# A change to a kernel

A Trainium2 kernel in Tile for eight cores. Each change is traced through the code before it is run; then its result is given, and at the end why.

## The inputs

From the reference program:

~~~python
kernel_name = 'mk_xattn_ffn_d1_seqx_r4_b780c4'
~~~

The reference program's inputs, by name, type and shape, before any split over the cores:

~~~text
x: bfloat16 [1, 2048, 256]
ctx_1024: bfloat16 [1, 1601, 256]
L0_xattn_Wq: bfloat16 [256, 256]
L0_xattn_bq: bfloat16 [256]
L0_xattn_Wk: bfloat16 [256, 256]
L0_xattn_bk: bfloat16 [256]
L0_xattn_Wv: bfloat16 [256, 256]
L0_xattn_bv: bfloat16 [256]
L0_xattn_Wo: bfloat16 [256, 256]
L0_xattn_bo: bfloat16 [256]
L0_ffn_w1: bfloat16 [1024, 256]
L0_ffn_b1: bfloat16 [1024]
L0_ffn_w2: bfloat16 [256, 1024]
L0_ffn_b2: bfloat16 [256]
~~~

## The kernel

This version passes the check below.

~~~python
import concourse.bass as bass
from concourse import mybir
from concourse.kernels.custom_comms.operand import get_peer_info
from concourse.libnrt import PhysicalAddress, logical_to_physical_core_id
from concourse.masks import make_identity
A = mybir.ActivationFunctionType
O = mybir.AluOpType
X = mybir.AxisListType.X
f32 = mybir.dt.float32
bf = mybir.dt.bfloat16
i32 = mybir.dt.int32
f16 = mybir.dt.float16
PSUM = bass.MemoryType.PSUM
S = 1601
NB = 13
NCH = 32
LAST = S - 12 * 128
MAGIC = 1536.0
BIG = 2.0**80
EPS = 1e-5
FLOOR1 = 256e-5 * EPS
FLOOR2 = 1e-5 * EPS**0.5
GROUPS = [list(range(8))]
def input_shard_spec():
    ax = ("core_a", "core_b", "hbm")
    return {
        "x": (None, ax, None),
        "L0_ffn_w1": (ax, None),
        "L0_ffn_w2": (None, ax),
    }
def kernel(tc, ins, outs):
    nc = tc.nc
    x, ctx = ins["x"], ins["ctx_1024"]
    wq, wk, wv, wo = (ins["L0_xattn_W" + c] for c in "qkvo")
    bq, bv, bo = (ins["L0_xattn_b" + c] for c in "qvo")
    w1, b1, w2, b2 = (ins["L0_ffn_" + n] for n in ("w1", "b1", "w2", "b2"))
    out = outs[0]
    with tc.sbuf_pool(name="sb", bufs=1) as p:
        def T(shape, dt, name):
            return p.tile(shape, dt, name=name)
        xs = T([128, 2, 256], bf, "xs")
        nc.sync.dma_start(out=xs[:], in_=x[0].rearrange("(p t) d -> p t d", t=2))
        brow = T([1, 3, 256], bf, "brow")
        wq_s = T([128, 2, 256], bf, "wq_s")
        wk_s = T([128, 2, 256], bf, "wk_s")
        nc.sync.dma_start(out=wq_s[:], in_=wq[:, :].rearrange("(k p) d -> p k d", p=128))
        nc.sync.dma_start(out=wk_s[:], in_=wk[:, :].rearrange("(k p) d -> p k d", p=128))
        cx = T([128, NB, 256], bf, "cx")
        for c in range(3):
            nc.sync.dma_start(
                out=cx[:, 4 * c : 4 * c + 4, :],
                in_=ctx[0, 512 * c : 512 * c + 512, :].rearrange("(j p) d -> p j d", p=128),
            )
            if c == 0:
                nc.sync.dma_start(out=brow[:, 0, :], in_=bq[None, :])
        nc.sync.dma_start(out=cx[:LAST, 12, :], in_=ctx[0, 1536:S, :])
        w1s = T([128, 256], bf, "w1s")
        w2s = T([128, 2, 128], bf, "w2s")
        nc.sync.dma_start(out=w1s[:], in_=w1[:, :])
        nc.sync.dma_start(out=w2s[:], in_=w2[:, :].rearrange("(k p) f -> p k f", p=128))
        wo_s = T([128, 2, 256], bf, "wo_s")
        wv_s = T([128, 2, 256], bf, "wv_s")
        nc.sync.dma_start(out=wo_s[:], in_=wo[:, :].rearrange("(k p) d -> p k d", p=128))
        nc.sync.dma_start(out=wv_s[:], in_=wv[:, :].rearrange("(k p) d -> p k d", p=128))
        nc.sync.dma_start(out=brow[:, 1, :], in_=bv[None, :])
        nc.sync.dma_start(out=brow[:, 2, :], in_=bo[None, :])
        b1r = T([128, 1024], bf, "b1r")
        nc.sync.dma_start(out=b1r[:], in_=b1[None, :].to_broadcast([128, 1024]))
        b2b = T([128, 256], bf, "b2b")
        G = nc.gpsimd
        idb = T([128, 128], bf, "idb")
        make_identity(nc, idb[:])
        warm = T([128, 512], bf, "warm")
        nc.vector.addr_align(256, offset=206, max_nops=0)
        nc.vector.memset(warm[:], 0.0)
        tiny = T([128, 1], f32, "tiny")
        nc.scalar.activation(out=tiny[:], in_=warm[:, 0:1], func=A.Exp)
        mhalf = T([128, 2], f32, "mhalf")
        nc.vector.memset(mhalf[:], -0.5)
        magic = T([128, 1], f32, "magic")
        nc.vector.memset(magic[:], MAGIC)
        phalf = T([128, 1], f32, "phalf")
        nc.vector.memset(phalf[:], 0.5)
        mone = T([128, 1], f32, "mone")
        nc.vector.memset(mone[:], -1.0)
        nmagic = T([128, 1], f32, "nmagic")
        nc.vector.memset(nmagic[:], -MAGIC)
        onesb = T([128, 128], bf, "onesb")
        nc.vector.memset(onesb[:], 1.0)
        onesf = T([128, 128], f32, "onesf")
        nc.vector.memset(onesf[:], 1.0)
        idh = T([128, 128], f16, "idh")
        nbig = T([128, 128], bf, "nbig")
        ctxT = [T([128, 2, 512 if c < 3 else LAST], bf, f"ctxT{c}") for c in range(4)]
        xnT = [T([128, 2, 128], bf, f"xnT{t}") for t in range(2)]
        wqk = T([128, 2, 256], bf, "wqk")
        qb = T([128, 2], f32, "qb")
        qT = [T([128, 2, 128], bf, f"qT{t}") for t in range(2)]
        part = T([128, 2], f32, "part")
        junk = T([128, 256], f32, "junk")
        tot = T([128, 2], f32, "tot")
        totg = T([128, 8, 2], f32, "totg")
        wraw = T([128, 512], bf, "wraw")
        bcol = T([128, 4], bf, "bcol")
        woT = T([128, 2, 256], bf, "woT")
        wvo = T([128, 2, 256], bf, "wvo")
        bsum = T([128, 256], f32, "bsum")
        slot = T([128, 512], bf, "slot")
        every = T([128, 8, 512], bf, "every")
        xn = [T([128, 256], bf, f"xn{t}") for t in range(2)]
        rs = [T([128, 1], f32, f"rs{t}") for t in range(2)]
        mv = [T([128, 2], f32, f"mv{t}") for t in range(2)]
        P = [[T([128, 512 if c < 3 else LAST], bf, f"P{t}{c}") for c in range(4)] for t in range(2)]
        E = [T([128, 512 if c < 3 else LAST], f32, f"E{c}") for c in range(4)]
        MK = [T([128, 512 if c < 3 else LAST], bf, f"MK{c}") for c in range(4)]
        M8 = [T([128, 32], f32, f"M8{t}") for t in range(2)]
        NM = [T([128, 1], f32, f"NM{t}") for t in range(2)]
        FL = T([128, NCH], bf, "FL")
        FI = T([1, 4], i32, "FI")
        FX = T([128, 2], bf, "FX")
        cand = [T([128, NCH, 8], f32, f"cand{t}") for t in range(2)]
        cand2 = T([128, NCH * 8], f32, "cand2")
        rsum = [T([128, 4], f32, f"rsum{t}") for t in range(2)]
        res = [T([128, 7, 256], bf, f"res{t}") for t in range(2)]
        wk1 = T([128, S], f32, "wk1")
        wk2 = T([128, S], f32, "wk2")
        wkp = T([128, S], bf, "wkp")
        cnt = T([128, 1], f32, "cnt")
        pp_cm = tc.psum_pool(name="ps", bufs=1)
        pp = pp_cm.__enter__()
        def B(tag, shape, dt):
            return pp.tile(shape, dt, name="p" + tag, tag=tag, bufs=1)
        ENG = {mybir.EngineType.PE, mybir.EngineType.Activation, mybir.EngineType.DVE, mybir.EngineType.Pool}
        with tc.manual_schedule(engines=ENG):
            pwarm = B("x", [128, 512], f32)
            def dummy(n):
                for i in range(n):
                    nc.tensor.matmul(pwarm[:], warm[:, 0:128], warm[:], start=True, stop=True)
            def lnstat(t):
                st = T([128, 6], f32, f"st{t}")
                nc.vector.bn_stats(out=st[:], in_=xs[:, t, :])
                nc.vector.bn_aggr(out=mv[t][:], in_=st[:])
                nc.vector.tensor_scalar(out=rs[t][:], in0=mv[t][:, 1:2], scalar1=EPS, scalar2=None, op0=O.add)
                G.tensor_tensor(out=rs[t][:], in0=rs[t][:], in1=mhalf[:, 0:1], op=O.pow)
            pcs = {}
            def ctx_t(c, half=None):
                if half is None:
                    pc = B(("a2", "x", "b1", "x")[c], [128, 2, 512], bf)
                    js, off = range(4 if c < 3 else 1), 0
                else:
                    pc = B(("a2", "a1")[half], [128, 2, 256], bf)
                    js, off = range(2 * half, 2 * half + 2), 256 * half
                for j in js:
                    rows = 128 if c < 3 else LAST
                    for k in range(2):
                        nc.tensor.transpose(
                            pc[:, k, j * 128 - off : j * 128 - off + rows],
                            cx[:rows, 4 * c + j, k * 128 : (k + 1) * 128],
                            idb[:rows, :rows],
                        )
                pcs[c, half] = pc
            def ctx_e(c, eng, half=None):
                w = 512 if c < 3 else LAST
                pc = pcs[c, half]
                d = slice(0, w) if half is None else slice(256 * half, 256 * half + 256)
                src = pc[:, :, :w] if half is None else pc[:]
                if eng == "v":
                    nc.vector.tensor_copy(out=ctxT[c][:, :, d], in_=src)
                else:
                    nc.scalar.activation(out=ctxT[c][:, :, d], in_=src, func=A.Copy)
            def xn_(t):
                nc.vector.tensor_scalar(
                    out=xn[t][:], in0=xs[:, t, :], scalar1=mv[t][:, 0:1], scalar2=rs[t][:],
                    op0=O.subtract, op1=O.mult,
                )
            pxt, pqs = {}, {}
            def xn_t(t):
                pxt[t] = B("b2", [128, 2, 128], bf)
                for k in range(2):
                    nc.tensor.transpose(pxt[t][:, k, :], xn[t][:, k * 128 : (k + 1) * 128], idb[:])
            def proj(t):
                for j in range(2):
                    pq = pqs[t, j] = B(("b0", "r" if t == 0 else "x")[j], [128, 128], f32)
                    for k in range(2):
                        nc.tensor.matmul(
                            pq[:], wqk[:, k, j * 128 : (j + 1) * 128], xnT[t][:, k, :], start=k == 0, stop=k == 1
                        )
            def qt(t, engs):
                for j in range(2):
                    if engs[j] == "v":
                        nc.vector.tensor_scalar(
                            out=qT[t][:, j, :], in0=pqs[t, j][:], scalar1=1.0 / 16, scalar2=qb[:, j : j + 1],
                            op0=O.mult, op1=O.add,
                        )
                    else:
                        nc.scalar.activation(
                            out=qT[t][:, j, :], in_=pqs[t, j][:], func=A.Identity, scale=1.0 / 16,
                            bias=qb[:, j : j + 1],
                        )
            SC = [[None] * 4, [None] * 4]
            def score(t, c):
                w = 512 if c < 3 else LAST
                if c < 3:
                    tl = B("ab"[t] + str(c), [128, 512], f32)
                    SC[t][c] = tl[:, :]
                else:
                    SC[t][c] = R[:, 65 * t : 65 * t + 65]
                parts = [slice(0, 256), slice(256, 512)] if (t, c) == (0, 0) else [slice(0, w)]
                for i, d in enumerate(parts):
                    for k in range(2):
                        nc.tensor.matmul(
                            SC[t][c][:, d], qT[t][:, k, :], ctxT[c][:, k, d], start=k == 0 and i == 0, stop=k == 1,
                            skip_group_check=True,
                        )
            def scan_steps(t, c):
                n = 10 if c < 3 else 2
                w = 512 if c < 3 else LAST
                for i in range(n):
                    lo, hi = w * i // n, w * (i + 1) // n
                    nc.vector.max(out=cand[t][:, 10 * c + i, :], in_=SC[t][c][:, lo:hi])
                    yield
            def scan(t, c):
                for _ in scan_steps(t, c):
                    pass
            def top32(t):
                m8 = M8[t]
                src = cand[t][:].rearrange("p a b -> p (a b)")
                nc.vector.max(out=m8[:, 0:8], in_=src)
                yield
                for r in range(3):
                    nc.vector.match_replace(
                        out=cand2[:], in_to_replace=m8[:, 8 * r : 8 * r + 8], in_values=src, imm_value=-3.0e38
                    )
                    yield
                    src = cand2[:]
                    nc.vector.max(out=m8[:, 8 * r + 8 : 8 * r + 16], in_=src)
                    if r < 2:
                        yield
            def hidden(t):
                nc.vector.tensor_scalar(
                    out=FL[:], in0=cand[t][:, :, 7], scalar1=M8[t][:, 31:32], scalar2=None, op0=O.is_gt, op1=O.add,
                    accum_out=FX[:, t : t + 1],
                )
            dummy(4)
            dummy(2)
            lnstat(0)
            lnstat(1)
            G.tensor_scalar(out=nbig[:], in0=idb[:], scalar1=-BIG, scalar2=None, op0=O.mult)
            G.dma_start(out=b2b[:], in_=b2[None, :].to_broadcast([128, 256]))
            pw = B("r", [128, 2, 256], f32)
            for i in range(2):
                for o in range(2):
                    nc.tensor.matmul(
                        pw[:, i, :], wq_s[:, o, i * 128 : (i + 1) * 128], wk_s[:, o, :], start=o == 0, stop=o == 1
                    )
            nc.scalar.activation(out=wqk[:], in_=pw[:], func=A.Copy)
            xn_(0)
            pm = B("b1", [128, 512], f32)
            for i in range(2):
                nc.tensor.matmul(
                    pm[:, i : i + 1], brow[:, 0, i * 128 : (i + 1) * 128], onesb[0:1, 0:1], start=True, stop=True
                )
            nc.vector.tensor_copy(out=bcol[:, 0:2], in_=pm[:, 0:2])
            xn_t(0)
            nc.vector.tensor_copy(out=xnT[0][:], in_=pxt[0][:])
            for j in range(2):
                for o in range(2):
                    nc.tensor.matmul(
                        pm[:, 4 + j : 5 + j], wk_s[:, o, j * 128 : (j + 1) * 128], bcol[:, o : o + 1],
                        start=o == 0, stop=o == 1,
                    )
            nc.vector.tensor_scalar(out=qb[:], in0=pm[:, 4:6], scalar1=1.0 / 16, scalar2=None, op0=O.mult)
            ctx_t(0, 0)
            ctx_e(0, "v", 0)
            proj(0)
            ctx_t(0, 1)
            qt(0, "sv")
            ctx_e(0, "v", 1)
            xn_(1)
            ctx_t(1)
            ctx_e(1, "s")
            score(0, 0)
            ctx_t(2)
            xn_t(1)
            ctx_e(2, "s")
            scan(0, 0)
            score(0, 1)
            ctx_t(3)
            score(0, 2)
            nc.scalar.activation(out=xnT[1][:], in_=pxt[1][:], func=A.Copy)
            ctx_e(3, "s")
            proj(1)
            qt(1, "ss")
            R = B("r", [128, 512], f32)
            score(1, 3)
            score(0, 3)
            pt = B("x", [128, 512], bf)
            for k in range(2):
                nc.tensor.transpose(pt[:, k * 128 : k * 128 + 128], w1s[:, k * 128 : (k + 1) * 128], idb[:])
                nc.tensor.transpose(pt[:, 256 + k * 128 : 384 + k * 128], w2s[:, k, :], idb[:])
            nc.scalar.activation(out=junk[:], in_=w1s[:], func=A.Abs, accum_out=part[:, 0:1])
            nc.scalar.activation(out=junk[:], in_=w2s[:], func=A.Abs, accum_out=part[:, 1:2])
            nc.scalar.activation(out=wraw[:], in_=pt[:], func=A.Copy)
            scan(0, 1)
            scan(0, 2)
            scan(0, 3)
            scan_b = [scan_steps(1, c) for c in range(4)]
            next(scan_b[3])
            g_0 = top32(0)
            next(g_0)
            score(1, 0)
            pm = B("b2", [128, 512], f32)
            nc.tensor.matmul(pm[:, 0:2], onesf[:], part[:], start=True, stop=True)
            for i in range(2):
                nc.tensor.matmul(
                    pm[:, 2 + i : 3 + i], brow[:, 1, i * 128 : (i + 1) * 128], onesb[0:1, 0:1], start=True, stop=True
                )
            nc.scalar.activation(out=tot[:], in_=pm[:, 0:2], func=A.Copy)
            nc.scalar.activation(out=bcol[:, 2:4], in_=pm[:, 2:4], func=A.Copy)
            pt = B("x", [128, 2, 256], bf)
            for k in range(2):
                for c in range(2):
                    nc.tensor.transpose(
                        pt[:, k, c * 128 : c * 128 + 128], wo_s[:, c, k * 128 : (k + 1) * 128], idb[:]
                    )
            nc.scalar.activation(out=woT[:], in_=pt[:], func=A.Copy)
            nc.scalar.activation(out=NM[0][:], in_=M8[0][:, 0:1], func=A.Copy, scale=-1.0)
            score(1, 1)
            score(1, 2)
            pv = B("x", [128, 2, 256], f32)
            for k in range(2):
                for o in range(2):
                    nc.tensor.matmul(
                        pv[:, k, :], wv_s[:, o, k * 128 : (k + 1) * 128], woT[:, o, :], start=o == 0, stop=o == 1
                    )
            nc.scalar.activation(out=wvo[:], in_=pv[:], func=A.Copy)
            pb_ = R[:, 256:512]
            for o in range(2):
                nc.tensor.matmul(
                    pb_, bcol[:, 2 + o : 3 + o].to_broadcast([128, 128]), woT[:, o, :], start=False, stop=False,
                    skip_group_check=True,
                )
            nc.tensor.matmul(pb_, onesb[0:1, :], brow[:, 2, :], start=False, stop=True, skip_group_check=True)
            nc.scalar.activation(out=bsum[:], in_=pb_, func=A.Copy)
            def maskexp(t, cs):
                for c in cs:
                    nc.scalar.activation(out=MK[c][:], in_=SC[t][c], func=A.Relu, scale=-1.0, bias=M8[t][:, 31:32])
                    nc.tensor.matmul(SC[t][c], nbig[:], MK[c][:], start=False, stop=True, skip_group_check=True)
            def expsum(t, c):
                nc.scalar.activation(
                    out=P[t][c][:], in_=SC[t][c], func=A.Exp, bias=NM[t][:], accum_out=rsum[t][:, c : c + 1]
                )
            def keep_warm(n, bank="x"):
                pd = B(bank, [128, 512], f32)
                for i in range(n):
                    nc.tensor.matmul(pd[:], warm[:, 0:128], warm[:], start=True, stop=True)
            def one_scan():
                for g_ in scan_b:
                    try:
                        next(g_)
                        return True
                    except StopIteration:
                        pass
                return False
            def run(*gs):
                gs = list(gs)
                while gs:
                    for g_ in list(gs):
                        try:
                            next(g_)
                        except StopIteration:
                            gs.remove(g_)
            one_scan()
            for _ in g_0:
                one_scan()
            maskexp(0, range(4))
            while one_scan():
                pass
            Z = [[T([128, 1], f32, f"z{t}_{i}") for i in range(32)] for t in range(2)]
            def fill():
                hidden(0)
                yield
                nc.vector.tensor_copy(out=idh[:], in_=idb[:])
                yield
                nc.vector.tensor_reduce(out=Z[0][26][:], in_=rsum[0][:], axis=X, op=O.add)
                yield
                nc.vector.reciprocal(out=Z[0][27][:], in_=Z[0][26][:])
            def expe(c):
                nc.scalar.activation(out=E[c][:], in_=SC[1][c], func=A.Exp, bias=NM[1][:])
            g_t = top32(1)
            next(g_t)
            for c in range(4):
                expsum(0, c)
            nc.scalar.activation(out=NM[1][:], in_=M8[1][:, 0:1], func=A.Copy, scale=-1.0)
            run(g_t, fill())
            keep_warm(2)
            with tc.collective(replica_groups=GROUPS, shared_outs=[totg[:]], sems=1) as cc:
                inc = cc.remote_dma_broadcast_einops(totg[:], tot[:], remote_sem=cc.sems[0], repeat="R p f -> S p R f")
                cc.wait_inc(cc.sems[0], inc, acquire=[totg[:]])
            ws = T([128, 2], f32, "ws")
            ws4 = T([128, 4, 2], f32, "ws4")
            G.tensor_tensor(out=ws4[:], in0=totg[:, 0:4, :], in1=totg[:, 4:8, :], op=O.add)
            G.tensor_tensor(out=ws4[:, 0:2, :], in0=ws4[:, 0:2, :], in1=ws4[:, 2:4, :], op=O.add)
            G.tensor_tensor(out=ws[:], in0=ws4[:, 0, :], in1=ws4[:, 1, :], op=O.add)
            G.tensor_scalar(out=ws[:], in0=ws[:], scalar1=1.0 / 262144, scalar2=1e-5, op0=O.mult, op1=O.max)
            wsk = T([128, 1], f32, "wsk")
            G.tensor_scalar(out=wsk[:], in0=ws[:, 0:1], scalar1=1.0 / 256, scalar2=None, op0=O.mult)
            winv = T([128, 1], f32, "winv")
            idw = T([128, 128], f32, "idw")
            G.tensor_tensor(out=winv[:], in0=wsk[:], in1=mone[:], op=O.pow)
            hi = T([128, 2], f32, "hi")
            lo = T([128, 2], f32, "lo")
            G.tensor_scalar(out=hi[:], in0=ws[:], scalar1=0.5, scalar2=None, op0=O.mult)
            G.tensor_scalar(out=lo[:], in0=ws[:], scalar1=-0.5, scalar2=None, op0=O.mult)
            tn = T([128, 512], bf, "tn")
            xb = T([128, 2, 256], f32, "xb")
            for i in range(2):
                d = slice(256 * i, 256 * i + 256)
                G.tensor_scalar(out=slot[:, d], in0=wraw[:, d], scalar1=hi[:, i : i + 1], scalar2=None, op0=O.is_gt)
                G.tensor_scalar(out=tn[:, d], in0=wraw[:, d], scalar1=lo[:, i : i + 1], scalar2=None, op0=O.is_lt)
            G.tensor_tensor(out=slot[:, 0:512], in0=slot[:, 0:512], in1=tn[:], op=O.subtract)
            with tc.collective(replica_groups=GROUPS, shared_outs=[every[:]], sems=1) as cc:
                inc = cc.remote_dma_broadcast_einops(every[:], slot[:], remote_sem=cc.sems[0], repeat="R p f -> S p R f")
                G.tensor_scalar(out=idw[:], in0=idb[:], scalar1=winv[:], scalar2=None, op0=O.mult)
                for t in range(2):
                    G.tensor_tensor(out=xb[:, t, :], in0=xs[:, t, :], in1=bsum[:], op=O.add)
                cc.wait_inc(cc.sems[0], inc, acquire=[every[:]])
            w1T = every[:, :, 0:256].rearrange("p r (k f) -> p k r f", k=2)
            w2T = every[:, :, 256:512]
            ys = [T([128, 256], bf, f"y{t}") for t in range(2)]
            TG = [("a0", "a1", "a2", "x"), ("b0", "b1", "b2", "r")]
            PT = [T([128, NB, 128], bf, f"PT{t}") for t in range(2)]
            D = [{} for _ in range(2)]
            sqj = T([128, 256], bf, "sqj")
            x1s = [T([128, 256], f32, f"x1{t}") for t in range(2)]
            x1bs = [T([128, 256], f32, f"x1b{t}") for t in range(2)]
            cens = [T([128, 256], f32, f"cen{t}") for t in range(2)]
            q1s = [T([128, 256], f16, f"q1{t}") for t in range(2)]
            q1Ts = [T([128, 2, 128], bf, f"q1T{t}") for t in range(2)]
            dgs = [T([128, 128], bf, f"dg{t}") for t in range(2)]
            ges = [T([128, 1025], f32, f"ge{t}") for t in range(2)]
            for t in range(2):
                G.memset(ges[t][:, 1024:1025], FLOOR2)
            sqs = [T([128, 512], bf, f"sq{h}") for h in range(2)]
            q2s = [T([128, 1024], f16, f"q2{t}") for t in range(2)]
            q2Ts = [T([128, 8, 128], bf, f"q2T{t}") for t in range(2)]
            V = nc.vector
            def pt_t(t, c):
                if c < 3:
                    D[t]["pb", c] = B(TG[t][c], [128, 5, 128], bf)
                pb = D[t]["pb", min(c, 2)]
                if c < 3:
                    for j in range(4):
                        nc.tensor.transpose(pb[:, j, :], P[t][c][:, j * 128 : j * 128 + 128], idb[:])
                else:
                    pb = D[t]["pb", 3] = pb[:, 4, :] if t == 0 else B("r", [128, 128], bf)
                    nc.tensor.transpose(pb[:LAST, :], P[t][3][:], idb[:])
            def pt_e(t, c, engs):
                pb = D[t]["pb", c]
                prs = [(PT[t][:, 4 * c : 4 * c + 4, :], pb[:, 0:4, :])]
                if c == 2:
                    prs.append((PT[t][:LAST, 12, :], D[t]["pb", 3][:LAST, :]))
                for (o_, i_), eng in zip(prs, engs):
                    if eng == "v":
                        V.tensor_copy(out=o_, in_=i_)
                    else:
                        nc.scalar.activation(out=o_, in_=i_, func=A.Copy)
            uTs = [T([128, 2, 128], bf, f"uT{t}") for t in range(2)]
            def attn(t, c, pu=None, js=None):
                js = js or range(4 * c, 4 * c + 4 if c < 2 else NB)
                if pu is None and js[0] == 0:
                    D[t]["pu"] = B(TG[t][0], [128, 2, 128], f32)
                pu = D[t]["pu"] if pu is None else pu
                for j in js:
                    rows = 128 if j < 12 else LAST
                    for dk in range(2):
                        nc.tensor.matmul(
                            pu[:, dk, :], cx[:rows, j, dk * 128 : (dk + 1) * 128], PT[t][:rows, j, :],
                            start=j == 0 and dk == 0, stop=j == NB - 1 and dk == 1, skip_group_check=True,
                        )
            def ut(t, eng):
                if eng == "v":
                    V.tensor_copy(out=uTs[t][:], in_=D[t]["pu"][:])
                else:
                    nc.scalar.activation(out=uTs[t][:], in_=D[t]["pu"][:], func=A.Copy)
            vx = [T([128, 2, 256], bf, f"vx{i}") for i in range(2)]
            pvx = {}
            def vals(h):
                pb = pvx[h] = B(("x", "a1")[h], [128, 2, 256], f32)
                for i in range(2):
                    n = 256 * h + 128 * i
                    for k in range(2):
                        nc.tensor.matmul(
                            pb[:, i, :], ctxT[2][:, k, n : n + 128], wvo[:, k, :], start=k == 0, stop=k == 1
                        )
            def vals_e(h):
                nc.scalar.activation(out=vx[h][:], in_=pvx[h][:], func=A.Copy)
            def attn_v(js):
                if js[0] == 10:
                    D[1]["pa"] = B(TG[1][1], [128, 512], f32)
                for j in js:
                    nc.tensor.matmul(
                        D[1]["pa"][:, 0:256], PT[1][:, j, :], vx[j // 2 - 4][:, j % 2, :], start=j == 10, stop=False
                    )
            def proj_o(t, first=True):
                if first:
                    D[t]["pa"] = B("a2", [128, 512], f32)
                for k in range(2):
                    nc.tensor.matmul(
                        D[t]["pa"][:, 0:256], uTs[t][:, k, :], wvo[:, k, :], start=k == 0 and first, stop=k == 1
                    )
            def s_rinv(t):
                V.tensor_reduce(out=Z[t][26][:], in_=rsum[t][:], axis=X, op=O.add)
                V.reciprocal(out=Z[t][27][:], in_=Z[t][26][:])
            def s_x1(t):
                V.scalar_tensor_tensor(
                    out=x1s[t][:], in0=D[t]["pa"][:, 0:256], scalar=Z[t][27][:], in1=xb[:, t, :], op0=O.mult, op1=O.add,
                    accum_out=Z[t][6][:],
                )
            def s_cen(t):
                V.tensor_scalar(
                    out=cens[t][:], in0=x1s[t][:], scalar1=256.0, scalar2=Z[t][6][:], op0=O.mult, op1=O.subtract
                )
            def s_cmax(t):
                V.tensor_reduce(out=Z[t][8][:], in_=cens[t][:], axis=X, op=O.max, apply_absolute_value=True)
            def s_var(t):
                nc.scalar.activation(
                    out=sqj[:], in_=cens[t][:], func=A.Square, scale=1.0 / 4096, accum_out=Z[t][7][:]
                )
            def s_sd(t):
                z = Z[t]
                G.tensor_scalar(
                    out=z[9][:], in0=z[7][:], scalar1=1.0 + EPS, scalar2=EPS**2, op0=O.mult, op1=O.add
                )
                G.tensor_tensor(out=z[10][:], in0=z[9][:], in1=phalf[:], op=O.pow)
            def s_a1(t):
                z = Z[t]
                V.reciprocal(out=z[15][:], in_=z[10][:])
                G.tensor_scalar(
                    out=dgs[t][:], in0=idw[:], scalar1=z[12][:], scalar2=z[10][:], op0=O.mult, op1=O.mult
                )
                G.tensor_scalar(
                    out=z[13][:], in0=z[11][:], scalar1=z[15][:], scalar2=wsk[:], op0=O.mult, op1=O.mult
                )
            def s_q1(t):
                z = Z[t]
                V.tensor_scalar(
                    out=z[11][:], in0=z[8][:], scalar1=FLOOR1, scalar2=1.0 / 127, op0=O.max, op1=O.mult
                )
                V.reciprocal(out=z[12][:], in_=z[11][:])
                V.tensor_scalar(out=q1s[t][:], in0=cens[t][:], scalar1=z[12][:], scalar2=MAGIC, op0=O.mult, op1=O.add)
            def s_x1b(t):
                G.tensor_tensor(out=x1bs[t][:], in0=x1s[t][:], in1=b2b[:], op=O.add)
            def s_q1p(t):
                pb = D[t]["p1"] = B(TG[t][1], [128, 2, 128], f16)
                for k in range(2):
                    nc.tensor.transpose(pb[:, k, :], q1s[t][:, k * 128 : (k + 1) * 128], idh[:])
            def s_q1t(t, eng):
                pb = D[t]["p1"]
                if eng == "v":
                    V.tensor_scalar(out=q1Ts[t][:], in0=pb[:], scalar1=-MAGIC, scalar2=None, op0=O.add)
                else:
                    nc.scalar.activation(out=q1Ts[t][:], in_=pb[:], func=A.Identity, bias=nmagic[:])
            def ffn1(t, h):
                ph = D[t]["ph", h] = B(TG[t][2 + h], [128, 512], f32)
                for k in range(2):
                    nc.tensor.matmul(
                        ph[:], q1Ts[t][:, k, :], w1T[:, k, 4 * h : 4 * h + 4, :], start=k == 0, stop=False
                    )
            def ffn1b(t, h):
                nc.tensor.matmul(
                    D[t]["ph", h][:], dgs[t][:], b1r[:, 512 * h : 512 * h + 512], start=False, stop=True
                )
            def gelu(t, h):
                d = slice(512 * h, 512 * h + 512)
                nc.scalar.activation(out=ges[t][:, d], in_=D[t]["ph", h][:], func=A.Gelu, scale=Z[t][13][:])
            def gsq(t, h, eng="s"):
                d = slice(512 * h, 512 * h + 512)
                if eng == "s":
                    nc.scalar.activation(
                        out=sqs[h][:], in_=ges[t][:, d], func=A.Square, scale=1.0 / 32, accum_out=Z[t][18 + h][:]
                    )
                else:
                    V.scalar_tensor_tensor(
                        out=sqs[h][:], in0=ges[t][:, d], scalar=1.0 / 1024, in1=ges[t][:, d], op0=O.mult, op1=O.mult,
                        accum_out=Z[t][18 + h][:],
                    )
            def gmax(t, h):
                V.tensor_reduce(
                    out=Z[t][16 + h][:], in_=ges[t][:, 512 * h : 512 + 513 * h], axis=X, op=O.max,
                    apply_absolute_value=True,
                )
            def s_q2(t):
                z = Z[t]
                V.tensor_scalar(
                    out=z[22][:], in0=z[17][:], scalar1=z[16][:], scalar2=1.0 / 127, op0=O.max, op1=O.mult
                )
                yield
                V.reciprocal(out=z[25][:], in_=z[22][:])
            def s_ms(t, eng=V):
                z = Z[t]
                eng.tensor_scalar(out=z[20][:], in0=z[18][:], scalar1=EPS, scalar2=z[19][:], op0=O.add, op1=O.add)
                yield
                G.tensor_tensor(out=z[21][:], in0=z[20][:], in1=mhalf[:, 0:1], op=O.pow)
            def s_q2b(t, cols):
                z = Z[t]
                n = 0
                for eng, w in cols:
                    if eng in "vg":
                        (V if eng == "v" else G).tensor_scalar(
                            out=q2s[t][:, n : n + w], in0=ges[t][:, n : n + w], scalar1=z[25][:], scalar2=MAGIC,
                            op0=O.mult, op1=O.add,
                        )
                    else:
                        nc.scalar.activation(
                            out=q2s[t][:, n : n + w], in_=ges[t][:, n : n + w], func=A.Identity, scale=z[25][:],
                            bias=magic[:],
                        )
                    n += w
            def s_a2(t):
                z = Z[t]
                V.tensor_scalar(
                    out=z[30][:], in0=z[21][:], scalar1=z[22][:], scalar2=ws[:, 1:2], op0=O.mult, op1=O.mult
                )
            def s_q2p(t, h):
                pb = D[t]["p2", h] = B(TG[t][h], [128, 4, 128], f16)
                for r in range(4):
                    nc.tensor.transpose(pb[:, r, :], q2s[t][:, 512 * h + 128 * r : 512 * h + 128 * r + 128], idh[:])
            def s_q2t(t, h, lo, hi, eng):
                src = D[t]["p2", h][:, lo - 4 * h : hi - 4 * h, :]
                if eng == "v":
                    V.tensor_scalar(out=q2Ts[t][:, lo:hi, :], in0=src, scalar1=-MAGIC, scalar2=None, op0=O.add)
                else:
                    nc.scalar.activation(out=q2Ts[t][:, lo:hi, :], in_=src, func=A.Identity, bias=nmagic[:])
            def ffn2(t, lo, hi):
                if lo == 0:
                    D[t]["pf"] = B(TG[t][2], [128, 512], f32)
                for r in range(lo, hi):
                    nc.tensor.matmul(
                        D[t]["pf"][:, 0:256], q2Ts[t][:, r, :], w2T[:, r, :], start=r == 0, stop=r == 7
                    )
            def s_y(t):
                V.scalar_tensor_tensor(
                    out=ys[t][:], in0=D[t]["pf"][:, 0:256], scalar=Z[t][30][:], in1=x1bs[t][:], op0=O.mult, op1=O.add
                )
            def stt(c):
                V.scalar_tensor_tensor(
                    out=P[1][c][:], in0=SC[1][c], scalar=M8[1][:, 31:32], in1=E[c][:],
                    op0=O.is_ge, op1=O.mult, accum_out=rsum[1][:, c : c + 1],
                )
            def recount(t):
                for c in range(4):
                    w = 512 if c < 3 else LAST
                    sc = B(("a0", "a1", "b2", "r")[c], [128, 512], f32)[:, :w]
                    for k in range(2):
                        nc.tensor.matmul(sc, qT[t][:, k, :], ctxT[c][:, k, :], start=k == 0, stop=k == 1)
                    nc.scalar.activation(out=wk1[:, 512 * c : 512 * c + w], in_=sc, func=A.Copy)
                V.tensor_scalar(
                    out=wkp[:], in0=wk1[:], scalar1=M8[t][:, 31:32], scalar2=-32.0, op0=O.is_ge, op1=O.add,
                    accum_out=cnt[:],
                )
                pc = B("x", [128, 512], f32)
                nc.tensor.matmul(pc[0:1, 0:1], onesf[:, 0:1], cnt[:], start=True, stop=True)
                nc.scalar.activation(out=FI[:, 3:4], in_=pc[0:1, 0:1], func=A.Copy)
            def redo(t):
                src = wk1
                V.max(out=M8[t][:, 0:8], in_=src[:])
                for r in range(3):
                    V.match_replace(
                        out=wk2[:], in_to_replace=M8[t][:, 8 * r : 8 * r + 8], in_values=src[:], imm_value=-3.0e38
                    )
                    src = wk2
                    V.max(out=M8[t][:, 8 * r + 8 : 8 * r + 16], in_=src[:])
                nc.scalar.activation(out=NM[t][:], in_=M8[t][:, 0:1], func=A.Copy, scale=-1.0)
                nc.scalar.activation(out=wk2[:], in_=wk1[:], func=A.Exp, bias=NM[t][:])
                V.scalar_tensor_tensor(
                    out=wkp[:], in0=wk1[:], scalar=M8[t][:, 31:32], in1=wk2[:], op0=O.is_ge, op1=O.mult,
                    accum_out=Z[t][26][:],
                )
                V.reciprocal(out=Z[t][27][:], in_=Z[t][26][:])
                for lo, hi in ((0, 8), (8, 13)):
                    pb = B("x", [128, 8, 128], bf)
                    for j in range(lo, hi):
                        rows = 128 if j < 12 else LAST
                        nc.tensor.transpose(pb[:rows, j - lo, :], wkp[:, 128 * j : 128 * j + rows], idb[:])
                    n = min(hi, 12) - lo
                    nc.scalar.activation(out=PT[t][:, lo : lo + n, :], in_=pb[:, 0:n, :], func=A.Copy)
                nc.scalar.activation(out=PT[t][:LAST, 12, :], in_=pb[:LAST, 4, :], func=A.Copy)
                pu = D[t]["pu"] if t else B("a0", [128, 2, 128], f32)
                for c in range(3):
                    attn(t, c, pu)
                nc.scalar.activation(out=uTs[t][:], in_=pu[:], func=A.Copy)
                for k in range(2):
                    nc.tensor.matmul(
                        D[t]["pa"][:, 0:256], uTs[t][:, k, :], wvo[:, k, :], start=k == 0, stop=k == 1
                    )
                if t == 0:
                    s_x1(0)
                    s_cen(0)
                    s_cmax(0)
                    s_var(0)
            E_ = mybir.EngineType
            def flags(i):
                return nc.values_load(
                    FI[0:1, i : i + 1], engines=[E_.PE, E_.Activation, E_.DVE, E_.Pool], min_val=0, max_val=1 << 18,
                    skip_runtime_bounds_check_because="only compared with zero",
                )
            for c in range(4):
                pt_t(0, c)
            pt_e(0, 0, "s")
            pt_e(0, 1, "s")
            expe(0)
            stt(0)
            pt_e(0, 2, "ss")
            expe(1)
            hidden(1)
            stt(1)
            expe(2)
            stt(2)
            vals(0)
            attn(0, 0)
            attn(0, 1)
            vals(1)
            attn(0, 2)
            pt_t(1, 0)
            pf_ = B("a2", [128, 512], f32)
            nc.tensor.matmul(pf_[0:1, 0:2], onesb[:, 0:1], FX[:], start=True, stop=True)
            for t in range(2):
                nc.tensor.matmul(pf_[0:1, 2:3], onesb[:, 0:1], FX[:, t : t + 1], start=t == 0, stop=t == 1)
            ut(0, "s")
            nc.scalar.activation(out=FI[:, 0:3], in_=pf_[0:1, 0:3], func=A.Copy)
            expe(3)
            pt_e(1, 0, "s")
            vals_e(1)
            pt_t(1, 1)
            proj_o(0)
            stt(3)
            pt_t(1, 2)
            attn(1, 0)
            pt_t(1, 3)
            s_x1(0)
            V.tensor_reduce(out=Z[1][26][:], in_=rsum[1][:], axis=X, op=O.add)
            pt_e(1, 1, "v")
            s_cen(0)
            V.reciprocal(out=Z[1][27][:], in_=Z[1][26][:])
            pt_e(1, 2, "ss")
            vals_e(0)
            attn(1, 1)
            attn(1, 2, js=(12,))
            attn_v((10, 11))
            rv = flags(2)
            ut(1, "s")
            attn_v((8, 9))
            proj_o(1, False)
            s_cmax(0)
            s_var(0)
            with tc.If(rv > 0):
                for t in range(2):
                    rt = flags(t)
                    with tc.If(rt > 0):
                        recount(t)
                        ru = flags(3)
                        with tc.If(ru > 0):
                            redo(t)
            nc.scalar.activation(out=tiny[:], in_=E[3][:, 0:1], func=A.Gelu)
            s_q1(0)
            s_sd(0)
            s_x1(1)
            s_q1p(0)
            s_q1t(0, "v")
            s_cen(1)
            s_a1(0)
            s_cmax(1)
            s_var(1)
            keep_warm(2, "b0")
            ffn1(0, 0)
            ffn1b(0, 0)
            gelu(0, 0)
            ffn1(0, 1)
            s_q1(1)
            s_sd(1)
            s_a1(1)
            ffn1b(0, 1)
            s_q1p(1)
            s_q1t(1, "v")
            gelu(0, 1)
            gmax(0, 0)
            ffn1(1, 0)
            ffn1b(1, 0)
            s_x1b(0)
            s_x1b(1)
            gmax(0, 1)
            ffn1(1, 1)
            ffn1b(1, 1)
            keep_warm(1, "a2")
            gsq(0, 0)
            gsq(0, 1)
            gelu(1, 0)
            gelu(1, 1)
            g_q = s_q2(0)
            next(g_q)
            g_m = s_ms(0)
            next(g_m)
            run(g_q)
            s_q2b(0, (("v", 256), ("g", 256), ("g", 512)))
            run(g_m)
            gmax(1, 0)
            s_q2p(0, 0)
            s_q2p(0, 1)
            s_q2t(0, 0, 0, 4, "s")
            s_q2t(0, 1, 4, 8, "s")
            gmax(1, 1)
            run(s_q2(1))
            s_q2b(1, (("v", 512), ("g", 512)))
            gsq(1, 0)
            gsq(1, 1)
            ffn2(0, 0, 6)
            s_q2p(1, 0)
            s_q2p(1, 1)
            ffn2(0, 6, 8)
            s_a2(0)
            s_q2t(1, 0, 0, 4, "v")
            s_y(0)
            s_q2t(1, 1, 4, 8, "s")
            run(s_ms(1, G))
            s_a2(1)
            ffn2(1, 0, 8)
            s_y(1)
        pp_cm.__exit__(None, None, None)
        ov = out[0].rearrange("(r p t) d -> t p r d", r=8, t=2)
        with tc.collective(replica_groups=GROUPS, shared_outs=[r_[:] for r_ in res], sems=2) as cc:
            cc.wait_entry_barrier(synchronizes=[])
            for t in range(2):
                for arm in tc.SwitchCoreId([mybir.EngineType.Pool, mybir.EngineType.SP], n=128):
                    r = arm.logical % 8
                    cores = [
                        PhysicalAddress.from_phys(
                            logical_to_physical_core_id(arm.logical - r + i), node_id=arm.node_id_4
                        )
                        for i in range(8)
                    ]
                    if r == 0:
                        nc.sync.dma_start(out=ov[t][:, 0], in_=ys[t][:])
                        if t == 1:
                            total = sum(get_peer_info(c, arm.pa).peer_dma_mask.bit_count() for c in cores[1:])
                            for u in range(2):
                                cc.wait_inc(cc.sems[u], total, acquire=[res[u][:]])
                                nc.sync.dma_start(out=ov[u][:, 1:8], in_=res[u][:])
                    else:
                        peer = get_peer_info(arm.pa, cores[0])
                        cc.remote_dma(
                            res[t][:, r - 1, :], ys[t][:], remote_sem=cc.sems[t], pid=peer.peer_pid,
                            routing_id=peer.peer_routing_id, dma_engine_mask=peer.peer_dma_mask,
                        )
~~~

## The check

Each version is built for the chip and then run in the instruction-level simulator with its race detector on. The run must end, and the outputs must be finite and agree with the reference within bounds. A version can fail by a data race, a semaphore race, a deadlock, NaN or inf, wrong values, a read of memory that it has not written, or a refusal by the build. The simulator fills memory that was never written with NaN and refuses most reads of bytes that still belong to an earlier tile. Tile gives a tile its slot at its first write; tiles of one tag take their slots in the order in which the code first writes them, while other ready work may be reordered; a deadlock over slots is found when the kernel is built.

## Change 1, to the kernel above

~~~diff
--- before.py
+++ after.py
@@ -483,24 +483,23 @@
                     V.tensor_copy(out=uTs[t][:], in_=D[t]["pu"][:])
                 else:
                     nc.scalar.activation(out=uTs[t][:], in_=D[t]["pu"][:], func=A.Copy)
-            vx = [T([128, 2, 256], bf, f"vx{i}") for i in range(2)]
+            vx = T([128, 2, 256], bf, "vx")
             pvx = {}
-            def vals(h):
-                pb = pvx[h] = B(("x", "a1")[h], [128, 2, 256], f32)
+            def vals():
+                pvx[0] = B("a1", [128, 2, 256], f32)
                 for i in range(2):
-                    n = 256 * h + 128 * i
                     for k in range(2):
                         nc.tensor.matmul(
-                            pb[:, i, :], ctxT[2][:, k, n : n + 128], wvo[:, k, :], start=k == 0, stop=k == 1
-                        )
-            def vals_e(h):
-                nc.scalar.activation(out=vx[h][:], in_=pvx[h][:], func=A.Copy)
-            def attn_v(js):
-                if js[0] == 10:
-                    D[1]["pa"] = B(TG[1][1], [128, 512], f32)
-                for j in js:
+                            pvx[0][:, i, :], ctxT[2][:, k, 256 + 128 * i : 384 + 128 * i], wvo[:, k, :],
+                            start=k == 0, stop=k == 1,
+                        )
+            def vals_e():
+                nc.scalar.activation(out=vx[:], in_=pvx[0][:], func=A.Copy)
+            def attn_v():
+                D[1]["pa"] = B(TG[1][1], [128, 512], f32)
+                for i in range(2):
                     nc.tensor.matmul(
-                        D[1]["pa"][:, 0:256], PT[1][:, j, :], vx[j // 2 - 4][:, j % 2, :], start=j == 10, stop=False
+                        D[1]["pa"][:, 0:256], PT[1][:, 10 + i, :], vx[:, i, :], start=i == 0, stop=False
                     )
             def proj_o(t, first=True):
                 if first:
@@ -686,19 +685,15 @@
                     n = min(hi, 12) - lo
                     nc.scalar.activation(out=PT[t][:, lo : lo + n, :], in_=pb[:, 0:n, :], func=A.Copy)
                 nc.scalar.activation(out=PT[t][:LAST, 12, :], in_=pb[:LAST, 4, :], func=A.Copy)
-                pu = D[t]["pu"] if t else B("a0", [128, 2, 128], f32)
+                if t == 1:
+                    attn(1, 0, D[1]["pu"])
+                    return
+                pu = B("a0", [128, 2, 128], f32)
                 for c in range(3):
-                    attn(t, c, pu)
-                nc.scalar.activation(out=uTs[t][:], in_=pu[:], func=A.Copy)
-                for k in range(2):
-                    nc.tensor.matmul(
-                        D[t]["pa"][:, 0:256], uTs[t][:, k, :], wvo[:, k, :], start=k == 0, stop=k == 1
-                    )
-                if t == 0:
-                    s_x1(0)
-                    s_cen(0)
-                    s_cmax(0)
-                    s_var(0)
+                    attn(0, c, pu)
+                nc.scalar.activation(out=uTs[0][:], in_=pu[:], func=A.Copy)
+                proj_o(0)
+                s_x1(0)
             E_ = mybir.EngineType
             def flags(i):
                 return nc.values_load(
@@ -717,10 +712,9 @@
             stt(1)
             expe(2)
             stt(2)
-            vals(0)
             attn(0, 0)
             attn(0, 1)
-            vals(1)
+            vals()
             attn(0, 2)
             pt_t(1, 0)
             pf_ = B("a2", [128, 512], f32)
@@ -731,7 +725,7 @@
             nc.scalar.activation(out=FI[:, 0:3], in_=pf_[0:1, 0:3], func=A.Copy)
             expe(3)
             pt_e(1, 0, "s")
-            vals_e(1)
+            vals_e()
             pt_t(1, 1)
             proj_o(0)
             stt(3)
@@ -741,19 +735,8 @@
             s_x1(0)
             V.tensor_reduce(out=Z[1][26][:], in_=rsum[1][:], axis=X, op=O.add)
             pt_e(1, 1, "v")
-            s_cen(0)
-            V.reciprocal(out=Z[1][27][:], in_=Z[1][26][:])
+            rv = flags(2)
             pt_e(1, 2, "ss")
-            vals_e(0)
-            attn(1, 1)
-            attn(1, 2, js=(12,))
-            attn_v((10, 11))
-            rv = flags(2)
-            ut(1, "s")
-            attn_v((8, 9))
-            proj_o(1, False)
-            s_cmax(0)
-            s_var(0)
             with tc.If(rv > 0):
                 for t in range(2):
                     rt = flags(t)
@@ -762,12 +745,21 @@
                         ru = flags(3)
                         with tc.If(ru > 0):
                             redo(t)
+            s_cen(0)
+            V.reciprocal(out=Z[1][27][:], in_=Z[1][26][:])
+            s_cmax(0)
+            s_var(0)
+            attn(1, 1)
+            attn(1, 2, js=(8, 9, 12))
+            ut(1, "s")
+            attn_v()
             nc.scalar.activation(out=tiny[:], in_=E[3][:, 0:1], func=A.Gelu)
             s_q1(0)
             s_sd(0)
+            s_q1p(0)
+            proj_o(1, False)
+            s_q1t(0, "v")
             s_x1(1)
-            s_q1p(0)
-            s_q1t(0, "v")
             s_cen(1)
             s_a1(0)
             s_cmax(1)
~~~

### Trace

1. The diff, hunk by hunk.
 - `vx` becomes one [128,2,256] bf16 tile. `vals()` writes only a tag `a1` tile, `vals_e()` copies it, and `attn_v()` does two matmuls into tag `b1`.
 - `redo`: for t=1 it re-runs `attn(1, 0, D[1]["pu"])` and returns. For t=0 it uses tag `a0`, then `proj_o(0)` (a new `a2` tile) and `s_x1(0)`.
 - Main sequence: `vals(0)` goes, and `vals()` stands where `vals(1)` stood; `vals_e()` likewise.
 - `rv = flags(2)` moves before `pt_e(1, 2, "ss")`. The blocks `s_cen(0)`, reciprocal, `s_cmax(0)`, `s_var(0)`, `attn(1, 1)`, the rest of `attn`, `ut(1)` and `attn_v` move behind the If.
 - `s_q1p(0)`, `proj_o(1, False)` and `s_q1t(0, "v")` now stand before `s_x1(1)`.

2. Is every context block counted once for t=1? `attn(1, 0)` takes j=0..3, `attn(1, 1)` takes j=4..7, and `js=(8, 9, 12)` takes the remaining raw blocks. `attn_v` takes `PT[1][:, 10 + i, :]` for i=0,1. Its values come from `ctxT[2][:, k, 256 + 128 * i : 384 + 128 * i]`. ctxT[2] begins at row 1024, block 8, so columns 256..383 are block 10 and 384..511 are block 11. All 13 blocks appear once. j=12 uses rows = 65 in both `cx` and `PT[1]`.

3. Do the accumulation flags still hold? In `attn`, start is true only for j=0, dk=0, and that clears the written-bits of all of bank b0. The dk=1 half then overwrites on j=0 and adds later. The stop comes at j=12, dk=1, still the last. With `js[0] == 8`, no new `pu` tile is made. In `attn_v`, start is at i=0 and i=1 adds. `proj_o(1, False)` has start `k == 0 and first` = False for both k, so it adds to the same 256 columns of b1, stopping at k=1. Between them `s_q1p(0)` now transposes into `a1`. The Trainium skill's PSUM page says a first matmul's clear, and a 2-byte transpose's, cover only the bank addressed, so b1 keeps its bits.

4. Is `pu` disturbed while it is open across the If? It lives in b0. `recount` takes a0, a1, b2, r and x. `redo` takes x, a0 and a2. None is b0. For t=1, `redo` rewrites `PT[1]` blocks 0..12 and calls `attn(1, 0, pu)`, whose j=0 start clears the bank again, so the old partial from blocks 0..3 is overwritten. The unfinished earlier group is covered by `skip_group_check=True`. After the If, blocks 4..9 and 12 read the rewritten PT[1], and so does `attn_v`.

5. Which tiles hold the tags that the If body wants?
 - a1: `pvx[0]`, read by `vals_e()` before the If.
 - b2 and r: the pt tiles of t=1, read by `pt_e(1, 2, "ss")`, which still precedes the If.
 - x: nothing live, since the value tile on x is gone.
 - a0: `D[0]["pu"]`, read by `ut(0, "s")`.
 - a2: `D[0]["pa"]`, read by the first `s_x1(0)` before the If.
 All are released ahead. The new a2 tile of `redo(0)` is read by `s_x1(0)` inside the branch, and no later line reads `D[0]["pa"]`. The next a2 tile is `ffn1(0, 0)`, after the If. No slot cycle appears.

6. Does the redo path leave correct statistics? `redo(0)` writes `Z[0][27]`, then `s_x1(0)` rewrites `x1s[0]` and `Z[0][6]`. `s_cen(0)`, `s_cmax(0)` and `s_var(0)` now come after the If and read the final values in either case. `redo(1)` writes `Z[1][26]`; the earlier `tensor_reduce` into it stands before the If, and the reciprocal after it, so `Z[1][27]` is recomputed from the right sum. That removes the suspicion that moving the reciprocal loses the corrected sum.

7. Is the early `flags(2)` ahead of its data? FI[:, 0:3] is written by `nc.scalar.activation(out=FI[:, 0:3], ...)` after `ut(0, "s")`, well before the load in program order; Tile tracks the read. The value stays in `rv` while `pt_e(1, 2)` is issued. `recount` writes only FI[:, 3:4], a different element.

8. Can the manual order deadlock behind the If? Tensor order: `attn(1,1)`, `attn(1,2)`, `attn_v`, `s_q1p(0)`, `proj_o(1)`. Vector order: `s_cen(0)`, reciprocal, `s_cmax(0)`, `s_q1(0)`, `s_q1t(0)`, `s_x1(1)`. Scalar order: `s_var(0)`, `ut(1)`, the Gelu. `s_q1p(0)` needs `q1s[0]`, which needs only Vector work fed by `x1s[0]`. `proj_o(1)` needs `ut(1)`, which needs the earlier `attn`. `s_q1t(0)` needs `s_q1p(0)`, earlier on the tensor queue than `proj_o`. `s_x1(1)` needs `proj_o(1)`, which needs nothing after `s_q1t`. The chain runs forward only.

9. Slots after the If: `attn_v` first writes b1 after the pt tile (1,1), read by `pt_e(1, 1, "v")` before the If. `s_q1p(0)` takes a1 after `vals_e` and any `recount`. `keep_warm(2, "b0")` comes after `ut(1, "s")` reads pu. `s_q1p(1)` takes b1 after `s_x1(1)`. Each has its reader earlier in code order.

10. And `vals()` itself: a1 was pt tile (0,1), read by `pt_e(0, 1, "s")`, issued before `expe(0)`. The output is 2*256*4 = 2048 bytes, exactly one bank. The copy to `vx` shrinks SBUF by one tile. `vals_e` follows `pt_e(1, 0, "s")` on Scalar, which depends on `pt_t(1, 0)`; that follows `vals()` on the tensor queue, so no loop arises. `idh`, used by `s_q1p`, was filled long before.

11. Bank conflicts: every cross-engine use of one bank is through one tile or a slot release, and Tile orders both. In `redo(0)`, the Scalar copy of `pu` (a0) precedes `proj_o(0)` through `uTs[0]`.

12. Forecast: no fault was found. The riskiest access is the `pu` accumulation left open in b0 across the If, with a restart inside `redo(1)`; `start=j == 0 and dk == 0` together with tags that never touch b0 closes it. A smaller doubt is the new a2 tile first written inside a nested branch; its reader is inside too. A pass is expected.

Verdict before the run: it passes the check (chance of passing: 86 in 100).

### Result

The version passed the check.

## Why change 1 passed

A near version read memory that it had not written, or went out of bounds:

~~~text
concourse.bass_interp.WorkerFailure: Worker process crashed during simulation: 1 (exit code 1), 3 (exit code 1), 4 (exit code 1), 5 (exit code 1), 7 (exit code 1), 8 (exit code 1)
Worker 1 raised RuntimeError: Attempt to read data for psum tensor pb0_861 (id: 55) accessed memory that's potentially conflicting with
- pb0_680 (line 132, id: 37)
(The other workers' errors are in this exception's `raised`, and on stderr.)
~~~

From that version to this one:

~~~diff
--- before.py
+++ after.py
@@ -687,5 +687,5 @@
                 nc.scalar.activation(out=PT[t][:LAST, 12, :], in_=pb[:LAST, 4, :], func=A.Copy)
                 if t == 1:
-                    attn(1, 0)
+                    attn(1, 0, D[1]["pu"])
                     return
                 pu = B("a0", [128, 2, 128], f32)
~~~

The easiest place to break was the attention sum `pu`. `attn(1, 0)` opens it in tag `b0` before the If, and `attn(1, 1)` and `attn(1, 2, js=(8, 9, 12))` finish it after.

`attn` makes a new tile under `if pu is None and js[0] == 0`, storing it in `D[1]["pu"]`. Python traces that line even inside a branch that a core skips at run time. In the near version `redo` called `attn(1, 0)`, so a second `b0` tile was traced in the nested If. Every later use of `D[1]["pu"]`, `ut(1, "s")` included, then referred to it. Its start matmul (`start=j == 0 and dk == 0`) lies in the branch.

The message fits: reading `pb0_861` touched memory "potentially conflicting with" `pb0_680`. Likely `pb0_680` is the first `pu`, and the crashed workers skipped the branch; the message names neither.

Here `attn(1, 0, D[1]["pu"])` passes the tile in, so both paths leave one tile holding blocks 0 to 3. If the branch runs, the start matmul clears the bits of that bank, and the fresh sum replaces the old. No other If-body tag is `b0`: `recount` takes a0, a1, b2, r, x, and `redo` takes x, a0, a2.

The rule, from the code and the check: later code must read a tile that every path has written. Whether the run took the `redo(1)` path is not shown.

On a chip. No chip run of this version is shown, and a pass in the simulator leaves that open.

The trace in hindsight. The forecast was right. Step 4 decided it: it saw `pu` open across the If in b0, checked the branch's tags against b0, and saw that `redo` restarts `pu` itself. It did not spell out that the argument is what skips `if pu is None and js[0] == 0`, nor that a tile made in the branch would stay in `D[1]["pu"]` for skipped paths. Step 12 named this as the riskiest access, so the reason is right but incomplete. The result settles the slot and order doubts of steps 5, 8 and 9 for the build. The values after a taken `redo` branch are not shown to have been run.

To carry over. When an accumulation is left open across a runtime If, check that a helper traced inside the branch is handed the existing tile, because a tile it makes and stores there is what all later code uses even on paths that skip the branch.
